# A change to a kernel

A Trainium2 kernel in Tile. Each change is traced through the code before it is run; then its result is given, and at the end why.

## The inputs

From the reference program:

~~~python
kernel_name = 'mk_cond_resid_d1_seqx_r2_324d77'
_drawn_inputs = setup_inputs
def setup_inputs(seed: int=0):
    np.random.seed(seed)
    _w = jnp.asarray
    def _rec_inputs():
        import jax
        import jax.numpy as jnp
        _rk = jax.random.key(seed)
        x = 7.22e-05 + 1 * jax.random.normal(jax.random.fold_in(_rk, 1), (16, 512, 1024), jnp.float32)
        _lenS = 512 - jax.random.randint(jax.random.fold_in(_rk, 7), (16,), 0, max(1, 512 // 4) + 1, jnp.int32)
        _lenS2 = 512 - jax.random.randint(jax.random.fold_in(_rk, 8), (16,), 0, max(1, 512 // 4) + 1, jnp.int32)
        cond_2048 = jax.random.bernoulli(jax.random.fold_in(_rk, 11), 0.5063, (16, 1024)).astype(jnp.float32)
        return (x, cond_2048)
    x, cond_2048 = _rec_inputs()
    def _L0_cond_setup():
        import jax, jax.numpy as jnp
        import numpy as np
        NH = 8
        NEG = -1e+30
        key = jax.random.key(seed)
        k1, k2, k3, k4 = jax.random.split(key, 4)
        B, D, T = (4, 512, 1024)
        x = jax.random.normal(k1, (B, D, T), dtype=jnp.float32)
        mask = jax.random.randint(k2, (B, T), 0, 2).astype(jnp.float32)
        lim = float(np.sqrt(6.0 / (D + D)))
        Wq = jax.random.uniform(k3, (D, D), dtype=jnp.float32, minval=-lim, maxval=lim)
        Wo = jax.random.uniform(k4, (D, D), dtype=jnp.float32, minval=-lim, maxval=lim)
        return {'x': x, 'mask': mask, 'Wq': Wq, 'Wo': Wo}
    _L0_cond_all = _L0_cond_setup()
    _L0_cond_in = {k: v for k, v in _L0_cond_all.items() if k in ('Wq', 'Wo')}
    del _L0_cond_all
    return {'x': x, 'cond_2048': cond_2048, 'L0_cond_Wq': _L0_cond_in['Wq'], 'L0_cond_Wo': _L0_cond_in['Wo']}
def setup_inputs(seed=0):
    import zlib
    import numpy as np
    out = dict(_drawn_inputs(seed))
    spreads = {}
    factors = {}
    for name, (base, spread) in spreads.items():
        noise = np.random.default_rng([zlib.crc32(name.encode()), seed]).standard_normal(out[name].shape)
        drawn = base * np.exp(spread * noise) if base else spread * noise
        out[name] = jnp.asarray(drawn.astype(out[name].dtype))
    for name, factor in factors.items():
        out[name] = (out[name] * factor).astype(out[name].dtype)
    return out
~~~

## The kernel

This version passes the check below. Parts that the changes do not touch are left out, as marked.

~~~python
from contextlib import ExitStack, contextmanager
import numpy as np
import concourse.bacc as bacc
import concourse.bass as bass
import concourse.tile as tile
from concourse import mybir
from concourse.bass_utils import run_bass_kernel_spmd
from concourse.masks import make_identity
F32 = mybir.dt.float32
F32R = mybir.dt.float32r
F16 = mybir.dt.float16
I32 = mybir.dt.int32
AF = mybir.ActivationFunctionType
ALU = mybir.AluOpType
AX = mybir.AxisListType
PS = bass.MemoryType.PSUM
P = 128
D = 512
T = 1024
H = 8
DK = 64
NP = H // 2
DC = D // P
TB = T // P
SCALE = 0.125
# ... lines 26 to 29 left out
HG = H // 2
# ... lines 31 to 38 left out
HPO = 300
FIRST = {544: 40, 528: 54, 512: 0}
class Fast:
    def __init__(self, ctx, tc, x, x_nat, mask_t, wq_t, wo_t, out):
        self.tc, self.nc = tc, tc.nc
        self.x, self.x_nat, self.out = x, x_nat, out
        self.B = B = x.shape[0] // T
        self.wide = [512 if b in (0, B - 2, B - 1) else C if b < 5 else 528 for b in range(B)]
        self.kept = [C if b < B - 2 else 512 for b in range(B)]
        pool = lambda name, bufs, **k: ctx.enter_context(tc.tile_pool(name=name, bufs=bufs, **k))
        self.const = pool("const", 1)
        self.one = pool("one", 1)
        self.dram = pool("dram", 8, space=bass.MemoryType.DRAM)
        self.ps_m = pool("ps_m", 2, space=PS)
        self.begun = ExitStack()
        self.ps_0 = self.begun.enter_context(tc.tile_pool(name="ps_0", bufs=2, space=PS))
        self.ps_w = self.begun.enter_context(tc.tile_pool(name="ps_w", bufs=1, space=PS))
        self.context_out, self.left, self.read, self.spots, self.spot_reads = None, [], [], False, []
        self.main = lambda: pool("ps_s", 1, space=PS).tile([P, 6, 512], F32, tag="s", name="pss")
# ... lines 58 to 64 stand in the diff
        self.src = {"q": wq_t, "o": wo_t}
        self.setup(mask_t)
    def sb(self, shape, dt, tag, bufs=1):
        return self.one.tile(shape, dt, tag=tag, bufs=bufs, name=tag)
    def pm(self, shape):
        return self.ps_m.tile(shape, F32, tag="m", name="pm")
    def setup(self, mask_t):
        nc, const = self.nc, self.const
        B = self.B
        fixed = self.fixed = lambda name, shape, dt=F32: const.tile(shape, dt, name=name)
        self.mt = fixed("mt", [P, B, TB])
        nc.sync.dma_start(out=self.mt, in_=mask_t)
        self.tri = fixed("tri", [P, P], F16)
# ... lines 78 to 80 left out
        self.on16 = fixed("on16", [P, P], F16)
        nc.vector.memset(self.on16, 1.0)
        def iota(name, shape, pattern, base=0, mult=0, dt=F32):
            t = fixed(name, shape, dt)
# ... lines 85 to 89 left out
        self.kk_kept = fixed("kk_kept", [P, NB - 1])
        for k, first in ((0, P), (4, C)):
            nc.gpsimd.iota(self.kk_kept[:, k:k + 4], pattern=[[P, 4]], base=first, channel_multiplier=0,
# ... lines 93 to 95 left out
        self.ident = fixed("ident", [P, P])
        make_identity(nc, self.ident)
        self.slot5 = iota("slot5", [P, 5], [[P, 5]], 0, 1)
        self.row = iota("row", [P, C - NMIN], [[1, C - NMIN]], NMIN, 0)
        self.n = fixed("n", [P, B])
        self.lo = fixed("lo", [P, B, TB], F16)
        self.oht = fixed("oht", [P, B, TB, NB], F16)
        self.hit = fixed("hit", [P, B, 5])
        self.npad = fixed("npad", [P, B])
        self.ok = fixed("ok", [P, B])
        self.cap = fixed("cap", [P, B])
# ... lines 107 to 110 left out
        self.given16 = fixed("given16", [P, B, TB], F16)
        self.act16 = fixed("act16", [P, B, TB], F16)
        self.rank = fixed("rank", [P, B])
        self.least = fixed("least", [P, 1])
        self.base = fixed("base", [P, B])
        self.first_row = fixed("first_row", [1, B], I32)
        self.qt = fixed("qt", [P, 2, HG, CT])
        self.number = iota("number", [P, B], [[1, B]], 0, 0)
        self.place = iota("place", [P, B], [[1, B]], -1, 0)
# ... lines 120 to 127 stand in the diff
            nc.gpsimd.memset(t[:, :, self.wide[0]:self.wide[0] + 2], 0.0)
        self.rcol = [fixed("rcol%d" % k, [P, P]) for k in range(2)]
# ... lines 130 to 138 stand in the diff
        nc.vector.tensor_reduce(self.low, self.ident.rearrange("p (r k t) -> p k r t", r=HG, k=2)[:, 1], AX.XY, ALU.add)
        self.sign = fixed("sign", [P, 1])
        nc.vector.tensor_scalar(self.sign, self.low, -2.0, 1.0, ALU.mult, ALU.add)
    def load(self, name, c, half=None, after=None):
        if name not in self.w:
            self.w[name] = tuple(self.fixed("w" + name + k, [P, DC, D], F16) for k in "hl")
        cols = slice(0, D) if half is None else slice(half * D // 2, (half + 1) * D // 2)
        raw = self.sb([P, D], F32, *(("xa", 13) if name == "q" else ("xi", 8)))[:, cols]
# ... lines 147 to 156 left out
    def order(self):
        nc, B = self.nc, self.B
        mh = self.given16
        nc.vector.tensor_scalar(mh, self.mt, 0.5, None, ALU.is_gt)
        pn = self.pm([P, B])
        for j in range(TB):
            nc.tensor.matmul(pn, lhsT=self.on16, rhs=mh[:, :, j], start=(j == 0), stop=(j == TB - 1))
        key = self.fixed("key", [P, B])
        nc.vector.scalar_tensor_tensor(key, pn, 32.0, self.number, ALU.mult, ALU.add)
        self.key = key
        nc.vector.tensor_reduce(self.least, key, AX.X, ALU.min)
# ... lines 168 to 170 left out
        with nc.allow_low_precision(reason="one of the terms is 0 or 1, the others are 0"):
            nc.vector.tensor_reduce(self.act16[:, 0], each, AX.X, ALU.add)
    def ranks(self):
        nc, B, key = self.nc, self.B, self.key
        more = self.sb([P, B, B], F16, "c", 4)
        nc.vector.tensor_tensor(more, key.unsqueeze(1).broadcast_to([P, B, B]), key.unsqueeze(2).broadcast_to([P, B, B]), ALU.is_gt)
        nc.vector.tensor_reduce(self.rank, more, AX.X, ALU.add)
    def placed(self, b0, b1):
        B, n = self.B, b1 - b0
# ... lines 180 to 183 left out
    def permute(self, b0, b1):
        nc, B, n = self.nc, self.B, b1 - b0
        at, mh = self.placed(b0, b1), self.given16
        each = self.sb([P, n, TB, B], F16, "hl", 2)
        nc.vector.tensor_tensor(each, at.unsqueeze(2).broadcast_to([P, n, TB, B]),
                                mh.rearrange("p b j -> p j b").unsqueeze(1).broadcast_to([P, n, TB, B]), ALU.mult)
        with nc.allow_low_precision(reason="one of the terms is 0 or 1, the others are 0"):
            nc.vector.tensor_reduce(self.act16[:, b0:b1], each, AX.X, ALU.add)
    def sources(self, b0, b1):
        nc, B, n = self.nc, self.B, b1 - b0
        base = self.base[:, b0:b1]
        who = self.placed(b0, b1)
        nc.vector.tensor_tensor(who, who, self.number.unsqueeze(1).broadcast_to([P, n, B]), ALU.mult)
        nc.vector.tensor_reduce(base, who, AX.X, ALU.add)
        nc.vector.tensor_copy(self.first_row[:, b0:b1], base[0:1, :])
        nc.vector.tensor_scalar(base, base, float(T), None, ALU.mult)
# ... lines 200 to 202 left out
    def slots(self, b0, b1):
        nc = self.nc
        B = b1 - b0
# ... lines 206 to 219 left out
        with self.tc.high_priority(offset=HPO):
            reads = [nc.vector.tensor_copy(n, pn),
# ... lines 222 to 243 left out
    def slots_of(self, b):
        nc = self.nc
        n = self.n[:, b:b + 1]
        mb = self.act16[:, b]
        whole, half = self.sb([P, 8, TB], F32, "c", 4), self.sb([P, TB, 2 * NB], F16, "c", 4)
        free, sign, put, base, slot, hi, far, lo = (whole[:, k] for k in range(8))
        ge, oh = half[:, :, :NB - 1], half[:, :, NB:]
        nc.vector.tensor_scalar(free, mb, -1.0, 1.0, ALU.mult, ALU.add)
        nc.vector.tensor_scalar(sign, mb, 2.0, -1.0, ALU.mult, ALU.add)
        nc.vector.tensor_tensor(put, self.tok, free, ALU.mult)
        pn = self.pm([P, 1])
        for j in range(TB):
            nc.tensor.matmul(pn, lhsT=self.on16, rhs=mb[:, j:j + 1], start=(j == 0), stop=(j == TB - 1))
        pr = self.pm([P, TB])
        nc.tensor.matmul(pr, lhsT=self.tri, rhs=mb, start=True, stop=False)
        for s in range(1, TB):
            self.pe = nc.tensor.matmul(pr[:, s:], lhsT=self.on16, rhs=mb[:, :TB - s], start=False, stop=(s == TB - 1)).ins
        nc.vector.tensor_copy(n, pn)
        nc.vector.scalar_tensor_tensor(base, free, n, put, ALU.mult, ALU.add)
        if b == 0:
            who = self.base[:, 0:1]
            nc.vector.scalar_tensor_tensor(who, n, -32.0, self.least, ALU.mult, ALU.add)
            nc.vector.tensor_copy(self.first_row[:, 0:1], who[0:1, :])
            nc.vector.tensor_scalar(who, who, float(T), None, ALU.mult)
        nc.vector.tensor_tensor(slot, sign, pr, ALU.mult)
        nc.vector.tensor_tensor(slot, slot, base, ALU.add)
        nc.vector.tensor_tensor(ge, slot.unsqueeze(2).broadcast_to([P, TB, NB - 1]),
                                self.kk_kept.unsqueeze(1).broadcast_to([P, TB, NB - 1]), ALU.is_ge)
        nc.vector.scalar_tensor_tensor(far, ge[:, :, 4], float(5 * P - C), slot, ALU.mult, ALU.add)
        nc.vector.tensor_reduce(hi, ge, AX.X, ALU.add)
        nc.vector.scalar_tensor_tensor(lo, hi, -float(P), far, ALU.mult, ALU.add)
        ol = self.st[b]["ol"] = self.sb([P, TB, P], F16, "tmp", 2)
        nc.vector.tensor_tensor(oh, hi.unsqueeze(2).broadcast_to([P, TB, NB]),
                                self.ionb.unsqueeze(1).broadcast_to([P, TB, NB]), ALU.is_equal)
        for j in range(TB):
            nc.vector.tensor_scalar(ol[:, j], self.io128, lo[:, j:j + 1], None, ALU.is_equal)
            if j == 2:
                nc.vector.tensor_tensor(self.oht[:, b], oh, self.tok.unsqueeze(2).broadcast_to([P, TB, NB]), ALU.mult)
# ... lines 282 to 284 left out
    def facts_sums(self, b0, b1):
        nc = self.nc
        B = b1 - b0
# ... lines 288 to 300 left out
        nc.vector.tensor_reduce(e, mb, AX.X, ALU.add)
# ... lines 302 to 304 left out
    def facts_end(self, b0, b1):
        nc = self.nc
        B = b1 - b0
# ... lines 308 to 311 left out
        with self.tc.high_priority(offset=HPO):
            self.seen(nc.vector.tensor_scalar(t, pe, float(T), None, ALU.is_equal))
# ... lines 314 to 320 left out
    def index(self, b):
# ... lines 322 to 330 left out
        self.seen(i)
        i = s["at"] = i.ins
        with self.behind(i):
# ... lines 334 to 339 left out
            A = s["A"] = self.wide[b]
# ... lines 341 to 345 left out
    def behind(self, *ins):
        with ExitStack() as st:
            for i in ins:
                st.enter_context(self.tc.issue_after(i))
            yield
    def once(self, dma, after):
        if after is not None:
            self.tc.add_manual_dep(dma.ins, after.name,
                                   mybir.DependencyInfo(mybir.DependencyClass.Sync, mybir.DependencyReason.DATA),
                                   reason="other transfers come first")
    def warm(self, n):
        t = self.ps_w.tile([P, 4, P], F32, tag="av", name="warm")
        with self.behind(self.pe):
            for _ in range(n):
                i = self.nc.tensor.matmul(t, lhsT=self.on16, rhs=self.on16.unsqueeze(1).broadcast_to([P, 4, P]), start=True, stop=True).ins
        self.pe = i
    def spot(self, n):
        return self.ps[:, 5, :n] if self.spots else self.pm([P, n])
    def spotted(self, i):
        if self.spots:
            self.other_banks(i.ins, *self.left)
        return i
    def seen(self, *reads):
        if self.spots:
            for i in reads:
                self.other_banks(i.ins, *self.left)
                self.spot_reads.append(i.ins)
    def needs(self, i, *others):
        for o in others:
            self.tc.add_manual_dep(i, o.name, mybir.DependencyInfo(mybir.DependencyClass.Sync, mybir.DependencyReason.DATA),
                                   reason="the same banks")
    def other_banks(self, i, *others):
        for o in others:
            self.tc.declare_no_dep(i, o, reason="other banks")
    def post(self, transfer, before=None, urgent=True):
        if self.paced:
# ... lines 382 to 386 left out
    def later(self, f):
        if self.paced:
# ... lines 389 to 391 left out
    def issue(self):
        line = self.urgent or self.spare
        if line:
            before, transfer = line.pop(0)
# ... lines 396 to 401 left out
    def rows(self, idx, tile):
        n = idx.shape[0]
        with self.behind(*self.pool):
            dma = self.nc.gpsimd.indirect_dma_start(out=tile[:n], out_offset=None, in_=self.x,
                                                    in_offset=bass.IndirectOffsetOnAxis(ap=idx, axis=0))
        self.once(dma, self.beat)
# ... lines 408 to 411 left out
    def gather_now(self, b, j):
        s = self.st[b]
        if j < 4:
            s["xa"].append(self.rows(s["idx"][:, j:j + 1], self.sb([P, D], F32, "xa", 13)))
        else:
            s["xt"] = self.rows(s["idx"][:s["A"] - 512, 4:5], self.sb([P, D], F32, "xt"))
    def start(self, b):
        s = self.st[b] = {"xa": [], "xx": [], "v": [], "c": [], "nm": [], "corr": [], "xm": []}
        s["ms2"] = self.sb([P, 2 * DC], F32, "ms2", 4)
    def source(self, b):
        self.st[b]["row"] = self.nc.values_load(self.first_row[0:1, b:b + 1], engines=[mybir.EngineType.SP], min_val=0,
                                                max_val=self.B - 1, skip_runtime_bounds_check_because="a rank's batch is one of all")
    def load_half(self, b, k, after=None):
        c, h = k // 2, k % 2
        if k == 0:
            self.source(b)
        t = self.sb([P, C], F32, "p", 12)[:, :T // 2]
        src = self.x_nat[bass.ds(self.st[b]["row"], 1), c * P:(c + 1) * P, h * T // 2:(h + 1) * T // 2].rearrange("o p t -> (o p) t")
        self.once(self.nc.sync.dma_start(out=t, in_=src), after)
        self.st[b]["xm"].append(t)
    def sum_half(self, b, k):
        s = self.st[b]
        with self.behind(*self.exp):
            self.nc.scalar.activation(s["xm"][k], s["xm"][k], AF.Copy, accum_out=s["ms2"][:, k:k + 1])
    def sum_all(self, b, c, other):
        s = self.st[b]
        if not other:
            return self.sum_half(b, c)
        with self.behind(self.last_hl), self.nc.allow_low_precision(reason="float32"):
            self.nc.vector.tensor_reduce(s["ms2"][:, c:c + 1], s["xm"][c], AX.X, ALU.add)
    def load_all(self, b, c, after=None):
# ... lines 443 to 448 left out
    def xsplit(self, dst, src, scaled=False):
        nc = self.nc
        with self.tc.high_priority(offset=HPO):
# ... lines 452 to 468 left out
        nc, B = self.nc, self.B
# ... lines 470 to 478 left out
    def xt(self, b, k):
        nc, s = self.nc, self.st[b]
        A = s["A"]
        n = P if k < 4 else A - 512
        if n:
            x = s["xa"][k] if k < 4 else s["xt"]
            if b == 0:
                pt = self.ps_0.tile([P, 2, D], F32, tag="s", name="pss")[:, 0, :DC * n].rearrange("p (c n) -> p c n", c=DC)
            else:
                pt = self.pm([P, DC, n])
            for c in range(DC):
                self.pe = nc.tensor.transpose(pt[:, c, :], x[:n, c * P:(c + 1) * P], self.ident[:n, :n]).ins
            self.last_xt = self.pe
            self.xsplit((slice(None), slice(None), slice(k * P, k * P + n)), pt)
            self.last_xs = self.xs
        if k == 4 and b:
            if b == 1 or b > 2 and A < self.wide[b - 1] and b not in self.extra:
                at = A + (b > 1)
                for t in (self.xh, self.xl):
                    nc.gpsimd.memset(t[:, :, at:at + 1], 0.0)
            for o, col in [(o, A + 1) for o in [self.extra.get(b)] if o is not None] + [(b, A)] * (b not in self.extra.values()):
                ms = self.sb([P, DC], F32, "ms", 2)
                m = self.st[o]["ms2"].rearrange("p (c h) -> p c h", h=2)
                if b == 1:
                    nc.vector.tensor_tensor(ms, m[:, :, 0], m[:, :, 1], ALU.add)
                nc.vector.tensor_scalar(ms, ms if b == 1 else self.st[o]["ms2"][:, :DC], SX / T, None, ALU.mult)
                self.xsplit((slice(None), slice(None), col), ms, True)
    def query(self, b, e, g):
        nc, s = self.nc, self.st[b]
        if e == 0 and g == 0:
            s["q"] = self.sb([P, DC, CQ], F32, "q")
        A = s["A"]
        cols = slice(0, A // 2) if g == 0 else slice(A // 2, A + 2)
        pq = self.pm([P, A // 2 + 2])[:, :cols.stop - cols.start]
        wh, wl = self.w["q"]
        k = 0
        for c in range(DC):
            for w, xx in ((wh, self.xh), (wh, self.xl), (wl, self.xh)):
                self.beat = nc.tensor.matmul(pq, lhsT=w[:, c, e * P:(e + 1) * P], rhs=xx[:, c, cols],
                                             start=(k == 0), stop=(k == 3 * DC - 1)).ins
                k += 1
        with self.tc.high_priority(offset=HPO):
            nc.scalar.activation(s["q"][:, e, cols], pq, AF.Copy, scale=1.0 / (SX * SW))
        if g:
            q = s["q"][:, e, NMIN:A]
            nc.vector.tensor_tensor(q, q, s["hr"], ALU.mult)
            if b in self.extra:
                o = self.st[self.extra[b]]
                if e == 0:
                    o["mq"] = self.sb([P, DC], F32, "mq", 5)
                nc.vector.tensor_scalar(o["mq"][:, e:e + 1], s["q"][:, e, A + 1:A + 2], SX, None, ALU.mult)
                o["mqs"] = e + 1
    def qsplit(self, b, e):
        nc, s = self.nc, self.st[b]
        A = s["A"]
        q = s["q"][:, e, :A]
        full = self.sb([P, 3, C], F16, "hl", 2)
        hl = full[:, :, :A]
        nc.vector.tensor_copy(hl[:, 0, :], q)
        nc.vector.tensor_tensor(hl[:, 1, :], q, hl[:, 0, :], ALU.subtract)
        self.last_hl = nc.vector.tensor_copy(hl[:, 2, :], hl[:, 0, :]).ins
        S = C if A > 512 else A
        if A < S:
            nc.vector.tensor_copy(full[:, :, A:], full[:, :, 512:A])
            hl = full
        xx = self.sb([P, 4, C], F16, "xx", 5)[:, :, :S]
        def spread():
            lo, up = slice(0, DK), slice(DK, P)
            nc.sync.dma_start(out=xx[lo, 0:2, :], in_=hl[lo, 0:2, :])
            nc.sync.dma_start(out=xx[up, 0:2, :], in_=hl[lo, 1:3, :])
            nc.sync.dma_start(out=xx[lo, 2:4, :], in_=hl[up, 0:2, :])
            self.last_xx = nc.sync.dma_start(out=xx[up, 2:4, :], in_=hl[up, 1:3, :]).ins
        self.later(spread)
        s["xx"].append(xx)
    def squares(self, v, dst, act=False, first=False):
        nc = self.nc
        sq = self.sb([P, H, DK], F32, "tmp", 2)[:, :v.shape[1]]
        if act:
            i = nc.scalar.activation(sq, v, AF.Square).ins
            if first:
                self.exp = [i]
        else:
            nc.vector.tensor_tensor(sq, v, v, ALU.mult)
        nc.vector.tensor_reduce(dst, sq, AX.X, ALU.add)
    def value(self, b, e):
# ... lines 564 to 570 stand in the diff
            else:
                for h in range(2):
                    nc.tensor.matmul(pv[:, k, h * DK:(h + 1) * DK], lhsT=s["xx"][e][:, 2 * h, k * P:(k + 1) * P],
                                     rhs=self.two, start=True, stop=True)
        v = self.sb([P, 4, P], F32, "v", 6)
        with self.tc.high_priority(offset=HPO):
            nc.scalar.copy(v, pv)
        s["v"].append(v)
        self.squares(v.rearrange("p k (h d) -> p (k h) d", h=2), s["sd"][:, e, :], e < 2 if b == 0 else e == 0, b == 0)
# ... lines 580 to 585 left out
    def value_tail(self, b, g):
# ... lines 587 to 591 left out
        pv = self.pm([P, 2, P])
        for k in range(2):
            nc.tensor.transpose(pv[:, k, :], q[:, k].rearrange("p r t -> p (r t)"), self.ident)
        v = self.sb([P, HG, DK], F32, "tmp", 2)
        split = lambda t: t.rearrange("p (k h) d -> p k h d", h=2)
        nc.vector.tensor_tensor(split(v), pv.rearrange("p k (h d) -> p k h d", h=2),
                                self.par.unsqueeze(1).unsqueeze(3).broadcast_to([P, 2, 2, DK]), ALU.mult)
        self.squares(v, s["sdt"][:, HG * g:HG * g + HG], g == (b > 0), b == 0)
        t = self.sb([P, 2, HG, DK], F32R, "vt", 3)
# ... lines 601 to 607 left out
    def shift(self, b, g):
        self.peaks(b, g)
        self.top(b, g)
        self.bottom(b, g)
    def peaks(self, b, g):
        nc, s = self.nc, self.st[b]
        hs = slice(HG * g, HG * g + HG)
        sm = self.smcol[g][:, :HG]
        nc.vector.tensor_reduce(sm.rearrange("p (e h) -> p e h", h=2),
                                s["sd"][:, 2 * g:2 * g + 2, :].rearrange("p e (k h) -> p e h k", h=2), AX.X, ALU.max)
        if s["A"] > 512:
            nc.vector.tensor_tensor(sm, sm, s["sdt"][:, hs], ALU.max)
    def top(self, b, g):
        nc, s = self.nc, self.st[b]
        pt = self.spot(P)
        self.spotted(nc.tensor.transpose(pt, self.smcol[g], self.ident))
        m = s["m"] = self.sb([P, 1], F32, "m", 2)
        with self.tc.high_priority(offset=HPO):
            self.seen(nc.vector.tensor_reduce(m, pt, AX.X, ALU.max))
    def bottom(self, b, g):
        nc, s = self.nc, self.st[b]
        m = s["m"]
        pb = self.spot(HG)
        s["at"] = self.spotted(nc.tensor.matmul(pb, lhsT=m.broadcast_to([P, P]), rhs=self.ident[:, :HG], start=True, stop=True)).ins
        nm = self.sb([P, HG + 1], F32, "nm", 4)
        with self.tc.high_priority(offset=HPO):
            self.seen(nc.vector.tensor_scalar(nm[:, :HG], pb, -SCALE, None, ALU.mult))
        t = self.sb([P, HG], F32, "nq", 2)
        nc.vector.tensor_tensor(t, nm[:, :HG], self.quad, ALU.mult)
        s["top"] = nc.vector.tensor_reduce(nm[:, HG:], t, AX.X, ALU.add).ins
        okm = self.sb([P, HG], F32, "okm")
        nc.vector.tensor_scalar(okm, nm[:, :HG], -MMAX, None, ALU.is_ge)
        nc.vector.scalar_tensor_tensor(okm, nm[:, :HG], -MMIN, okm, ALU.is_le, ALU.mult)
        ok1 = self.sb([P, 1], F32, "ok1")
        nc.vector.tensor_reduce(ok1, okm, AX.X, ALU.min)
        nc.vector.tensor_tensor(self.ok[:, b:b + 1], self.ok[:, b:b + 1], ok1, ALU.mult)
        corr = self.sb([P, HG + 1], F32, "corr", 6)
        nc.scalar.activation(corr, nm, AF.Exp)
        nc.vector.tensor_scalar(corr, corr, self.npad[:, b:b + 1], None, ALU.mult)
        s["nm"].append(nm)
        s["corr"].append(corr)
# ... lines 649 to 654 left out
    def tail_scores(self, b, p):
        nc, s = self.nc, self.st[b]
        A = s["A"]
        CH = A // 2
        if True:
            pt = self.ps[:, 0:2]
            for a in range(2):
                for g in range(2):
                    for r in range(HG):
                        xx, k = s["xx"][2 * p + r // 2], r % 2
                        self.beat = nc.tensor.matmul(pt[r * CT:(r + 1) * CT, g, :CH], lhsT=xx[:, 2 * k, 512:C],
                                                     rhs=xx[:, 2 * k + a, g * CH:(g + 1) * CH],
                                                     start=(a == 0), stop=(a == 1)).ins
                        self.other_banks(self.beat, self.left[0], self.left[3])
            t = self.sb([P, C], F32, "p", 12)[:, :A]
            self.left.append(nc.scalar.activation(t.rearrange("p (g c) -> p g c", g=2), pt[:, :, :CH], AF.Exp,
                                                  bias=s["nm"][p][:, HG:], scale=SCALE, accum_out=s["zt"][:, p:p + 1]).ins)
# ... lines 672 to 682 left out
    def scores(self, b, p, u):
        nc, s = self.nc, self.st[b]
        A = s["A"]
# ... lines 686 to 690 left out
        first = FIRST[A]
        places = [(k, 2 * u + i, first + (2 * k + i) * A) for k in range(2) for i in range(2)]
        last = []
        out = self.context_out
# ... lines 695 to 712 left out
        for n, (c0, c1, w, x) in enumerate(calls):
            with self.behind(*last), self.tc.high_priority(offset=HPO if n else 0):
                m = nc.tensor.matmul(flat[:, c0:c1], lhsT=w, rhs=x, start=banks[n] not in banks[:n], stop=banks[n] not in banks[n + 1:])
            if out and banks[n] < 4:
                self.other_banks(m.ins, out)
            elif out and banks[n] not in banks[:n]:
                self.needs(m.ins, out)
            self.other_banks(m.ins, *self.spot_reads)
            if alone and self.left:
                own = (1, 2, 3, 0)[banks[n]]
                if banks[n] not in banks[:n]:
                    self.needs(m.ins, self.left[own])
                self.other_banks(m.ins, *(e for k, e in enumerate(self.left) if k != own))
            elif n == 0 and self.left:
# ... lines 727 to 732 stand in the diff
        ps = {}
        for j in done:
            k, i, at = places[j]
            t = self.sb([P, C], F32, "p", 12)[:, :A]
            e = nc.scalar.activation(t, flat[:, at:at + A], AF.Exp, bias=s["nm"][p // 2][:, p % 2 * 2 + k:p % 2 * 2 + k + 1],
                                     scale=SCALE, accum_out=s["z"][:, 2 * p + k, i:i + 1]).ins
            self.other_banks(e, *self.spot_reads)
            self.exp = [e]
            self.left.append(e)
            if alone:
                self.other_banks(e, *(m for m, bank in zip(mms, banks) if bank != j))
            ps[k, i] = t
        if alone:
            self.left = [self.left[done.index(j)] for j in (3, 0, 1, 2)]
        s.setdefault("p", {}).setdefault(p, {}).update(ps)
    def attend(self, b, p, after=None):
        nc, s = self.nc, self.st[b]
        A = s["A"]
        CH = A // 2
        ps = s["p"].pop(p)
        pav = self.ps[:, 4:6, 240:240 + CH]
        first = []
        exps = self.left if after else []
        for g in (1, 0):
            cols = slice(g * CH, (g + 1) * CH)
            for i in range(3, -1, -1):
                for k in (1, 0):
                    with self.behind(*(first or ([after] if after else []))), self.tc.high_priority(offset=HPO):
                        mm = nc.tensor.matmul(pav[k * DK:(k + 1) * DK, g], lhsT=s["v"][p][:, i, k * DK:(k + 1) * DK],
                                              rhs=ps[k, i][:, cols], start=(i == 3), stop=(i == 0 and A == 512))
                    self.other_banks(mm.ins, *exps[(1 - g) * (self.reach > 512):])
                    if g == 0 and i == 3 and self.reach > 512:
                        self.needs(mm.ins, *exps[:1])
                    first = first or [mm.ins]
        self.pend = b, p, pav, exps
        self.spot_reads = []
    def attend_tail(self):
        b, p, pav, exps = self.pend
        exps = exps and self.left
        nc, s = self.nc, self.st[b]
        A = s["A"]
        CH = A // 2
        for g in (1, 0):
            for k in range(2 if A == C else 1 if A > 512 else 0):
                with self.tc.high_priority(offset=HPO):
                    mm = nc.tensor.matmul(pav[:, g], lhsT=s["vt"][p // 2][:, k, p % 2 * 2:p % 2 * 2 + 2, :],
                                          rhs=s["pt"][:, p % 2, g * CH:(g + 1) * CH], start=False, stop=(k == 1 or A < C))
                self.other_banks(mm.ins, *exps[1 - g:])
        c = self.sb([P, C], F32, "c", 4)
        with self.tc.high_priority(offset=HPO):
            self.context_out = nc.scalar.copy(c[:, :A].rearrange("p (g c) -> p g c", g=2), pav).ins
# ... lines 784 to 787 left out
    def recip_sums(self, b, p):
# ... lines 789 to 796 left out
        for h in range(2 if n else 0):
            q = (2 * p + h) % HG
            rows = slice(q * CT, q * CT + n)
            nc.vector.tensor_tensor(m[:n, h, 4:5], s["zt"][rows, g:g + 1], corr[rows, HG:], ALU.subtract)
# ... lines 801 to 803 left out
    def recip_rows(self, b, p):
        nc, s = self.nc, self.st[b]
        spot = self.spots and p == 3
        pt = self.spot(P) if spot else self.pm([P, P])
        i = nc.tensor.transpose(pt, self.rcol[p % 2], self.ident)
# ... lines 809 to 811 left out
        with self.tc.high_priority(offset=HPO):
            i = nc.vector.tensor_copy(rr, pt[:10])
            self.seen(*[i] * spot)
# ... lines 815 to 817 left out
        A = s["A"]
# ... lines 819 to 823 left out
    def norm_part(self, b, p, cols):
        nc, s = self.nc, self.st[b]
        c = s["c"][p][:, cols]
        self.once(nc.vector.tensor_tensor(c, c, s["rb"][p][:, cols], ALU.mult), self.beat)
# ... lines 828 to 834 left out
    def norm(self, b, p):
# ... lines 836 to 847 left out
        for k, o in enumerate(self.told.get(b, []) if p == NP - 1 else [], len(group) * CT):
# ... lines 849 to 852 left out
        A = s["A"]
# ... lines 854 to 856 left out
        self.once(nc.vector.tensor_tensor(c[:, :A], c[:, :A], s["rb"][p], ALU.mult), self.beat)
# ... lines 858 to 878 left out
    def project(self, b, i, *part):
# ... lines 880 to 882 left out
        with self.tc.high_priority(offset=HPO):
            read = self.plus(x, po)
# ... lines 885 to 893 left out
    def project_tail(self, b, *part):
# ... lines 895 to 897 left out
        told = self.told[b]
# ... lines 899 to 924 left out
    def scatter_now(self, idx, x):
        with self.behind(*(() if self.pool and self.pool[0] in self.scatters else self.pool)):
            dma = self.nc.gpsimd.indirect_dma_start(out=self.out, out_offset=bass.IndirectOffsetOnAxis(ap=idx, axis=0),
                                                    in_=x, in_offset=None)
        self.once(dma, self.beat)
# ... lines 930 to 934 left out
    def last(self, b):
# ... lines 936 to 940 left out
        self.paced = False
        s = self.st[b]
        self.spots = False
        pos = [self.pm([P, D])] + [self.ps[:, k, :] for k in range(3)]
# ... lines 945 to 948 left out
        with self.behind(self.recip):
# ... lines 950 to 957 left out
        self.read = []
# ... lines 959 to 965 left out
    def run(self, flag):
        B = self.B
        L = lambda f, *a: lambda: f(*a)
# ... lines 969 to 972 left out
        def xt(n):
            return [(0.45, L(self.xt, n, c)) for c in range(4)] + [(0.25, L(self.xt, n, 4))]
        def query(n, e, g):
            u = [(1.37, L(self.query, n, e, g))]
            return u + [(0, L(self.qsplit, n, e))] if g else u
        def value(n, e):
            return [(0.45, L(self.value, n, e))]
# ... lines 980 to 985 left out
        self.told = {}
# ... lines 987 to 990 left out
        for i, e in enumerate(ends):
# ... lines 992 to 994 left out
            if e < B - 1:
                tails[e + 1] = e
                past = sum(self.told.values(), [])
                self.told[e] = [o for o in range(B) if o not in past and (o <= e + 1 or o == self.extra.get(e + 1))]
        assert sorted(sum(self.told.values(), [])) == list(range(B)) and sum(rests.values(), []) == list(range(B))
# ... lines 1000 to 1003 left out
        for c in range(DC):
            self.load("q", c, 1)
        halves = [self.split("q", c, h) for h in range(2) for c in range(DC)]
        wide = []
# ... lines 1008 to 1042 stand in the diff
        def wide_rest(c):
            with self.behind(self.last_hl):
                wide[c]()
# ... lines 1046 to 1084 stand in the diff
                free, sums, rows, third, tail, rest = {}, [], [], [], [], []
                if b:
                    sums, rows, third = [(0, L(self.recip_sums, o, 3))], [(0.1, L(self.recip_rows, o, 3))], [(0, L(self.norm, o, 3))]
                if n < B:
                    if b in tails:
                        free[0] = [L(self.late, o, 4)]
                        tail = [(2.6, L(self.project_tail, o))] + [(0, L(self.spread, x)) for x in rests[b] if x in self.told[o]]
                    for x in rests.get(b, []):
                        free.setdefault(0, []).extend(L(self.late, x, j) for j in range(5, 9))
                        rest += [(0, L(self.rest, x, j)) for j in range(5, 9)]
                    early = [(0, L(self.spread, x)) for x in rests.get(b, []) if b not in tails or x not in self.told[o]]
# ... lines 1096 to 1098 left out
                pk, tp, bt = ((lambda o, g, f=f, c=c: [(c, L(f, o, g))]) for f, c in ((self.peaks, 0), (self.top, 0.1), (self.bottom, 0.1)))
                new = [g for g in groups if b == g[0] - 2], [g for g in groups if b == g[0] - 1]
                turn = [(0.1, L(self.recip_rows, b, 1))]
                if n < B:
                    q, x, v = (lambda e, g: query(n, e, g)), xt(n), (lambda e: [(0.25, L(self.value, n, e))])
# ... lines 1104 to 1110 left out
                    if b:
                        pre = [(0, L(f, *g)) for g in new[0] for f in (self.permute, self.active)]
                        post = [(0.3, L(self.slots, *g)) for g in new[0]] + [(0, L(self.facts_sums, *g)) for g in new[1]]
                        end = [(0.1, L(self.facts_end, *g)) for g in new[1]]
                        plan = {(0, 0): sums + x[:2], (0, 1): x[2:4],
                                (3, 0): rows + x[4:] + q(0, 0) + second, (3, 1): pre + q(0, 1) + carry, (4, 0): value(b, 3),
# ... lines 1117 to 1120 left out
                                (14, 1): rest + pk(n, 0), (16, 0): P_(2) + take[3:], (16, 1): q(3, 0) + tp(n, 0) + q(3, 1),
                                (17, 0): bt(n, 0) + v(2) + tc(1) + [(0, L(self.means, n))]}
                        carry = P_(3)
                    else:
# ... lines 1125 to 1131 stand in the diff
                                (11, 0): hot + q(1, 1) + turn,
                                (12, 0): tc(0) + v(0) + rng[:2] + q(2, 0), (13, 0): index + q(2, 1),
                                (14, 0): tv(0) + rng[2:] + take[:3], (14, 1): v(1) + pk(n, 0),
                                (16, 0): q(3, 0) + tp(n, 0) + q(3, 1) + take[3:], (16, 1): bt(n, 0),
                                (17, 0): v(2) + tc(1) + [(0, L(self.means, n))]}
                else:
# ... lines 1138 to 1140 left out
                    free[0] = come[0]
                    for c, l in zip(come[1:] + [[]], leave):
                        free[0] += c + l
                    plan = {(0, 0): sums + [(0, L(self.spread, x)) for x in rests[b]], (1, 1): second, (3, 0): rows + carry + value(b, 3) + pk(b, 1),
                            (7, 0): third + tp(b, 1) + P_(0) + bt(b, 1), (11, 0): P_(1), (13, 0): P_(2), (14, 1): [(0, self.ranges)],
                            (16, 1): P_(3)}
                if b in (1, 2):
                    plan[12, 1] += [(0, L(range_w, " oq"[b], c)) for c in range(DC)]
                if b == 0:
                    for c in range(DC):
                        free.setdefault(3 * c + 3, []).append(lambda c=c: self.load("o", c, None, self.beat))
                        free.setdefault((9, 10, 16, 17)[c], []).append(L(wide_high, c))
                if b == 1:
                    for c in range(DC):
                        free.setdefault(c, []).append(L(wide_rest, c))
# ... lines 1156 to 1158 left out
                for k, x in enumerate([x for x in (b + 2, self.extra.get(b + 2)) if x is not None and x < B]):
# ... lines 1160 to 1163 left out
                    for c in range(DC):
                        at = 3 * c + k + (0 if b else 4)
                        free.setdefault(at, []).append(L(self.load_all, x, c) if b else lambda x=x, c=c: self.load_all(x, c, self.beat))
                        free.setdefault(at + (2 if b + 2 in self.extra else 4), []).append(L(self.sum_all, x, c, b == 0 and x == 1))
                def fill(st, half):
                    for _, f in plan.get((st, half), []):
                        f()
                for st, (p, i) in enumerate(S):
                    soon, self.soon = self.soon, []
                    for f in soon + free.get(st, []):
# ... lines 1174 to 1177 left out
                    if i == 0:
                        for f in todo:
                            f(self.last_xt if p == 0 and b + 1 < B else self.beat)
# ... lines 1181 to 1185 left out
                    for _ in range(1 + (i in (0, 2, 3)) if b < B - 2 else -(-len(self.urgent + self.spare) // (N - st))):
                        self.issue()
                    fill(st, 1)
                    if i == 3:
                        todo.append(lambda after=None, b=b, p=p: self.attend(b, p, after))
                        if p < 3:
                            free.setdefault(st + 1, []).append(L(self.recip_sums, b, p))
                            if p != 1 or n == B:
                                free.setdefault(st + 2, []).append(L(self.recip_rows, b, p))
                            if p < 2:
                                free.setdefault(min(st + 8, N - 1), []).append(L(self.norm, b, p))
                self.st.pop(b - 4, None)
            stack.close()
        bad = self.const.tile([1, 1], F32, name="bad")
        self.nc.vector.tensor_reduce(bad, self.ok[0:1, :], AX.X, ALU.add)
        self.nc.vector.tensor_scalar(flag, bad, -1.0, float(B), ALU.mult, ALU.add)
def general_batch(tc, pools, consts, b, x, mask, out):
    nc = tc.nc
    big, wrk, small, ps_s, ps_t, ps_o = pools
    ident, wq, wo = consts
    bs = bass.ds(b, 1)
    xt = big.tile([P, TB, D], F32, name="g_xt")
    nc.sync.dma_start(out=xt, in_=x[bs].rearrange("o (j p) d -> p (o j) d", p=P))
    cm = big.tile([P, T], F32, name="g_cm")
# ... lines 1210 to 1213 left out
    neg = big.tile([P, T], F32, name="g_neg")
    nc.vector.tensor_scalar(neg, cm, -1.0, -NEG, ALU.add, ALU.mult)
    xT = big.tile([P, DC, T], F32, name="g_xT")
# ... lines 1217 to 1279 left out
def general(tc, x, mask, wq_t, wo_t, out, B):
# ... lines 1281 to 1283 left out
    with ExitStack() as c:
# ... lines 1285 to 1288 left out
        ident = k.tile([P, P], F32, name="g_ident")
# ... lines 1290 to 1296 left out
def attention_kernel(tc, x, x_nat, mask_t, mask, wq_t, wo_t, out):
    nc = tc.nc
    B = x.shape[0] // T
    with tc.tile_pool(name="flag", bufs=1) as fp:
# ... lines 1301 to 1305 left out
        with tc.If(bad > 0):
            first = nc.vector.memset(flag, 0)
            for i in fast.scatters:
                tc.add_manual_dep(first.ins, i.name, mybir.DependencyInfo(mybir.DependencyClass.Sync, mybir.DependencyReason.DATA),
# ... lines 1310 to 1312 left out
    B = x.shape[0]
# ... lines 1314 to 1329 left out
    B, d, t = x.shape
    return np.ascontiguousarray(np.transpose(r.results[0]["y_out"].reshape(B, t, d), (0, 2, 1)))
~~~

## The check

Each version is built for the chip and then run in the instruction-level simulator with its race detector on. The run must end, and the outputs must be finite and agree with the reference within bounds. A version can fail by a data race, a semaphore race, a deadlock, NaN or inf, wrong values, a read of memory that it has not written, or a refusal by the build. The simulator fills memory that was never written with NaN and refuses most reads of bytes that still belong to an earlier tile. Tile gives a tile its slot at its first write; tiles of one tag take their slots in the order in which the code first writes them, while other ready work may be reordered; a deadlock over slots is found when the kernel is built.

## Change 1, to the kernel above

~~~diff
--- before.py
+++ after.py
@@ -58,7 +58,7 @@
         self.st = {}
         self.scatters = []
         self.exp, self.pool = [], []
-        self.paced, self.beat = False, None
+        self.paced, self.beat, self.between = False, None, {}
         self.urgent, self.spare = [], []
         self.soon = []
         self.w, self.raw = {}, {}
@@ -120,8 +120,6 @@
         nc.gpsimd.memset(self.place[:, 0:1], float(B - 1))
     def setup2(self):
         nc, fixed = self.nc, self.fixed
-        self.quad = fixed("quad", [P, HG])
-        nc.vector.tensor_reduce(self.quad, self.ident.rearrange("p (r t) -> p r t", r=HG), AX.X, ALU.add)
         self.xh = fixed("xh", [P, DC, CQ], F16)
         self.xl = fixed("xl", [P, DC, CQ], F16)
         for t in (self.xh, self.xl):
@@ -130,9 +128,13 @@
         self.smcol = [fixed("smcol%d" % k, [P, P]) for k in range(2)]
         for t in self.rcol + self.smcol:
             nc.gpsimd.memset(t, 0.0)
+        self.big = fixed("big", [P, self.B + 2 * DC])
+    def setup3(self):
+        nc, fixed = self.nc, self.fixed
+        self.quad = fixed("quad", [P, HG])
+        nc.vector.tensor_reduce(self.quad, self.ident.rearrange("p (r t) -> p r t", r=HG), AX.X, ALU.add)
         self.two = fixed("two", [P, DK], F16)
         nc.vector.tensor_tensor(self.two, self.ident[:, :DK], self.ident[:, DK:], ALU.add)
-        self.big = fixed("big", [P, self.B + 2 * DC])
         self.par = fixed("par", [P, 2])
         nc.vector.tensor_tensor(self.par, self.quad[:, 0:2], self.quad[:, 2:4], ALU.add)
         self.low = fixed("low", [P, 1])
@@ -564,7 +566,7 @@
         nc, s = self.nc, self.st[b]
         if e == 0:
             s["sd"] = self.sb([P, DC, H], F32, "sd")
-        pv = self.pm([P, 4, P])
+        pv = self.pm([P, 4, P]) if b or e > 1 else self.ps_0.tile([P, 2, D], F32, tag="s", name="pss")[:, 0].rearrange("p (k n) -> p k n", k=4)
         for k in range(4):
             if b == 0:
                 nc.tensor.transpose(pv[:, k, :], s["q"][:, e, k * P:(k + 1) * P], self.ident)
@@ -727,6 +729,8 @@
                 self.needs(m.ins, *self.left)
             last = [m.ins]
             mms.append(m.ins)
+            if n in self.between:
+                self.between.pop(n)()
         self.beat = last[0]
         self.left, self.context_out, self.reach = [], None, A
         done = sorted(range(4), key=lambda j: len(banks) - banks[::-1].index(j)) if alone else (3, 0, 1, 2)
@@ -1008,35 +1012,41 @@
         def wide_high(c):
             with self.behind(*self.exp):
                 wide.append(self.split("o", c))
+        stack = ExitStack()
+        stack.enter_context(self.tc.manual_schedule(engines={mybir.EngineType.PE}))
         with self.tc.high_priority(offset=HPO):
             self.order()
             self.slots_of(0)
-        self.warm(5)
+        self.warm(7)
         self.index(0)
         for j in range(4):
             self.gather(0, j)
-        self.warm(13)
         with self.behind(self.st[0]["at"], self.pe):
             for f in halves:
                 f()
-            self.ranks()
-            self.permute(1, 2)
+            with self.tc.high_priority(offset=HPO):
+                self.ranks()
+                self.permute(1, 2)
             self.setup2()
         for i in range(DC):
             self.load_half(0, i)
-        for k in range(3):
-            with self.behind(self.pe):
-                self.xt(0, k)
-            self.warm(2)
-            if k == 2:
-                for i in range(DC, 2 * DC):
-                    self.load_half(0, i, self.pe)
-        def slots1():
-            with self.behind(self.pe):
-                self.sources(1, 2)
-                self.slots_of(1)
+        self.warm(12)
+        sums0 = [(0, L(self.sum_half, 0, k)) for k in range(2 * DC)]
+        for _, f in sums0[:4]:
+            f()
+        self.xt(0, 0)
+        with self.tc.high_priority(offset=HPO):
+            self.slots_of(1)
+        self.setup3()
+        self.warm(1)
+        self.xt(0, 1)
+        self.warm(2)
+        self.xt(0, 2)
+        for i in range(DC, 2 * DC):
+            self.load_half(0, i, self.pe)
         def index1():
             with self.behind(self.last_xs):
+                self.sources(1, 2)
                 self.index(1)
                 self.facts_sums(0, 2)
         g1 = [(0, L(self.gather, 1, j)) for j in range(5)]
@@ -1046,39 +1056,36 @@
         def range_w(name, c):
             with self.behind(self.last_hl):
                 self.range_w(name, c)
-        def shift0():
-            with self.tc.high_priority(offset=HPO):
-                self.shift(0, 0)
-        first = query(0, 0, 0) + xt(0)[3:] + [(0, slots1)] + query(0, 1, 0) + query(0, 0, 1)
-        sums0 = [(0, L(self.sum_half, 0, k)) for k in range(2 * DC)]
-        split1 = query(0, 1, 1)[1:]
-        first += sums0[:4] + value(0, 0) + query(0, 1, 1)[:1] + [(0, index1)]
-        first += value(0, 1) + split1 + sums0[4:] + query(0, 2, 0) + g1[:2] + query(0, 2, 1)[:1]
+        first = query(0, 0, 0) + xt(0)[3:] + query(0, 1, 0) + [(0, index1)] + sums0[4:6] + query(0, 0, 1)
+        first += query(0, 1, 1) + sums0[6:] + value(0, 0) + value(0, 1) + query(0, 2, 0) + query(0, 2, 1)[:1] + g1
         first += [(0, L(self.sources, 2, B))]
-        first += [(0, shift0)]
         for _, f in first:
             f()
-        with self.behind(self.st[0]["top"]):
-            for _, f in query(0, 2, 1)[1:]:
-                f()
-        first_top = self.st[0]["top"]
         self.begun.close()
         self.ps = self.main()
+        def largest():
+            with self.tc.high_priority(offset=HPO):
+                self.peaks(0, 0)
+                self.top(0, 0)
+        def told():
+            with self.tc.high_priority(offset=HPO):
+                self.bottom(0, 0)
+            with self.behind(self.st[0]["top"]):
+                self.qsplit(0, 2)
+        self.between = {1: largest, 5: told}
         def apart(f, *a):
             def run():
-                with self.behind(first_top):
+                with self.behind(self.st[0]["top"]):
                     f(*a)
             return run
         self.paced = True
         groups = [(2, 4), (4, 8), (8, 11), (11, B - 2), (B - 2, B)]
         todo, carry = [], []
         if True:
-            stack = ExitStack()
             for b in range(B + 1):
                 o, n = b - 1, b + 1
                 if b == 0:
                     self.spots = True
-                    stack.enter_context(self.tc.manual_schedule(engines={mybir.EngineType.PE}))
                 if b == B:
                     self.last(o)
                     break
@@ -1125,7 +1132,7 @@
                         pre = [(0, L(f, *g)) for g in new[0] for f in (self.permute, self.active)]
                         post = [(0.3, L(self.slots, *g)) for g in new[0]]
                         rng0 = [(0, apart(self.range_x, 0, c)) for c in range(DC)]
-                        plan = {(0, 0): g1[2:] + query(0, 3, 0) + value(0, 2) + rng0,
+                        plan = {(0, 0): query(0, 3, 0) + value(0, 2) + rng0,
                                 (3, 0): query(0, 3, 1) + [(0.1, L(self.facts_end, 0, 2))] + x[:1] + value(0, 3) + pk(b, 1),
                                 (5, 0): x[1:4], (5, 1): x[4:],
                                 (7, 0): pre + tp(b, 1) + q(0, 0) + bt(b, 1) + q(0, 1), (8, 1): q(1, 0) + post,
~~~

### Trace

1. The hunks, in order.
- `__init__`: adds the dict `self.between`.
- `setup2`: `quad` leaves, `big` is declared here; the new `setup3` takes `quad`, `two`, `par`, `low`, `sign` (pool `const`).
- `value`: for b=0, e=0 and 1, `pv` comes from `ps_0`, tag "s", a [P,2,D] tile, first half viewed as [P,4,128].
- `scores`: after matmul n, the hook `between[n]` runs once.
- `run`, prologue: `manual_schedule` for PE starts earlier; `warm` counts become 7, 12, 1, 2; `sums0[:4]` and `slots_of(1)` move ahead, `setup3` is called after `slots_of(1)`; `sources(1, 2)` moves into `index1`; the list `first` is reordered and takes all five gathers of batch 1.
- `shift(0, 0)` and `qsplit(0, 2)` move into the hooks `largest` (n=1) and `told` (n=5).
- The old `stack` and the old `manual_schedule` entry go.
- `plan[0, 0]` loses `g1[2:]`.

2. Are the `setup3` constants written before their first reads? `setup3` is traced after `slots_of(1)`. `quad` is read in `bottom`, `par` in `value_tail`, `two` only in the `else` branch of `value` (b > 0). All of these are traced later. `setup2` keeps only memsets and declarations, so it needs none of them.

3. Is the new `pv` legal? D=512 fp32 is 2048 bytes, so `[:, 0]` is one bank and four transposes of 128 columns fill it. Tag "s" has two slots of two banks; the prologue total stays ps_m 2 + ps_0 4 + ps_w 1 = 7 of 8 banks. Writes on the tag run xt(0,0), (0,1), (0,2), (0,3), value(0,0), value(0,1). Each slot is freed by `xsplit` or by `nc.scalar.copy(v, pv)`, traced directly after its writer. Both calls precede `self.begun.close()`; `value(0, 2)` and `value(0, 3)` have e > 1 and take `pm`. The closed pool is never asked for a tile.

4. Does `slots_of(1)` need `sources(1, 2)` first? It reads `act16[:, 1]`, written by `permute(1, 2)` earlier. It touches `self.base` only under `if b == 0`. `sources(1, 2)` now sits ahead of `self.index(1)`, so `base[:, 1]` is written before it. The move is sound.

5. Do the five gathers fit tag "xa" (13 slots)? The four `load("q", ...)` raw tiles are consumed by `halves`. Batch 0 takes four tiles, read by xt(0,0..3) and again by `project`; batch 1 takes four plus one "xt" tile. `wide[0]` is 512, so `xt(0, 4)` has n=0 and batch 0 holds no "xt" tile. No slot cycle forms here.

6. Is `s["nm"][0]` present when `scores` needs it? `wide[0]`=512 and `FIRST[512]`=0 give places at columns 0, 512, 1024, 1536: banks 0 to 3 of `self.ps`. `told` runs after matmul 5 and appends `nm` in `bottom`. The Exp activations that read `s["nm"][p // 2]` are traced after the loop. The list `calls` is left out; the test `banks[n] not in banks[n + 1:]` shows several matmuls per bank, so index 5 exists with two per bank. The list entry is there in time, and `told` sets `s["top"]` before any `apart` call of `plan[0, 0]`.

7. Where do the hooks write in PSUM? In the old code `shift0` ran in `first`, with `self.spots` False, so `spot` returned `self.pm([P, n])`, a fresh tile. Now the hooks run inside the loop after `self.spots = True`, and `spot` returns `self.ps[:, 5, :n]`. `top` transposes into bank 5, columns 0 to 127, and VectorE reads them with `tensor_reduce(m, pt, ...)`. `bottom` writes bank 5, columns 0 to 3, and VectorE reads them with `tensor_scalar(nm[:, :HG], pb, ...)`.

8. Which dependencies are dropped around those accesses? `spotted` and `seen` call `other_banks(i.ins, *self.left)`. In the first `scores` call `self.left` is still `[]`, so nothing is dropped there. `seen` appends each VectorE read to `spot_reads`. Matmul n ≥ 2 then declares no dependency on the `top` read, n ≥ 6 on the `bottom` read, and each Exp on both. These pairs touch banks 0 to 3 against bank 5, which the Trainium skill, "PSUM — Partial Sum Buffer", describes as clean: different engines collide only within one bank and quadrant.

9. Do the bank-5 accesses stay ordered among themselves? The `top` transpose precedes its read by a plain read-after-write. The `bottom` matmul takes `lhsT=m.broadcast_to([P, P])`, and `m` is the output of that read, so it starts after the read ends. A later bank-5 writer is `attend(0, 0)`, into `self.ps[:, 4:6, 240:240 + CH]`. Its `other_banks` names only Exp instructions, and its `rhs` is `ps[k, i]`, made by an Exp whose bias is `nm`, the output of the `bottom` read. That chain closes the write-after-read.

10. Do the inserted PE instructions break an open accumulation group? The same page states that a first matmul clears the written-bits of its own bank only. The transpose and the `start=True` matmul target bank 5, while the open groups lie in banks 0 to 3. `attend` opens its bank-5 groups later with `start=(i == 3)`. Partial sums survive.

11. Can the fixed PE order deadlock? PE order is mm0, mm1, transpose, mm2 to mm5, `bottom` matmul, mm6 onward. The transpose waits on `peaks`, which reads `sd[:, 0:2]` from value(0,0) and value(0,1) in the prologue. `m` waits on the transpose only. The chain `with self.behind(*last)` runs forward. In the prologue, PE follows trace order: `warm(12)`, xt(0,0), the `slots_of(1)` matmuls, and so on, each waiting on work traced earlier. `load_half(0, i, self.pe)` waits on xt(0,2), and `sums0[4:]` follow it. Tag "m" has two slots: `pn` and `pr` of `slots_of(1)` are released by VectorE reads that need no later PE work. No cycle appears.

12. Is `s["xx"]` complete when read? `qsplit(0, 2)` now runs with `self.paced` True, so `spread` goes through `later`, whose paced branch is left out; `s["xx"].append(xx)` is immediate. `xx[2]` serves pair p=2, many stages on, and `value(0, 2)` for b=0 reads `s["q"]`, which `query(0, 2, 1)` wrote in `first`. With A=512, S=A and only columns 0 to 511 are copied. The order xx0, xx1, xx2, xx3 holds, since `query(0, 3, 1)` is at stage 3.

13. Are the token sums complete? `sums0[:4]`, `[4:6]` and `[6:]` cover k=0 to 7 once each. The first four follow the four loads; the rest follow the second loop of `load_half`, so `s["xm"][k]` exists at each call. Eight tiles fit tag "p" with 12 slots, and all are consumed in the prologue.

14. Weighing. No printed line gives a certain fault. The riskiest new access is the bank-5 write and VectorE read of `self.ps` in the middle of the first `scores` call, closed by `return self.ps[:, 5, :n]` lying outside banks 0 to 3 and by the `m` and `nm` data chains. A PSUM race from a dropped dependency ranks first among the remaining possibilities, a deadlock under the longer fixed PE order second. The forecast is that the version passes.

Verdict before the run: it passes the check (chance of passing: 66 in 100).

### Result

The version read memory that it had not written, or went out of bounds.

~~~text
RuntimeError: Attempt to read data for sbuf tensor nm_620 (id: 112) accessed memory that's uninitialized
~~~

## Trying a fix

The message says that an instruction read part of the SBUF tile nm_620 before it was written; it names no reader. In `bottom`, the `tensor_scalar` that reads `pb` also writes `nm[:, :HG]`. Change 1 calls `bottom(0, 0)` from hook `told`, with `self.spots` True, so `seen` puts that instruction in `spot_reads`. After the loop, each Exp takes its bias from this `nm`, yet `self.other_banks(e, *self.spot_reads)` drops its dependency on the writer. That removes the bias's read-after-write together with the bank dependency. Step 8 judged only the banks. Previously `shift0` ran with `spots` False. A repair can keep this one edge in `scores`; leaving the read out of `spot_reads` would also tie the matmuls to it. The `m` and `rr` reads feed no Exp bias.

~~~diff
--- before.py
+++ after.py
@@ -419,5 +419,5 @@
             s["xt"] = self.rows(s["idx"][:s["A"] - 512, 4:5], self.sb([P, D], F32, "xt"))
     def start(self, b):
-        s = self.st[b] = {"xa": [], "xx": [], "v": [], "c": [], "nm": [], "corr": [], "xm": []}
+        s = self.st[b] = {"xa": [], "xx": [], "v": [], "c": [], "nm": [], "made": [], "corr": [], "xm": []}
         s["ms2"] = self.sb([P, 2 * DC], F32, "ms2", 4)
     def source(self, b):
@@ -634,5 +634,7 @@
         nm = self.sb([P, HG + 1], F32, "nm", 4)
         with self.tc.high_priority(offset=HPO):
-            self.seen(nc.vector.tensor_scalar(nm[:, :HG], pb, -SCALE, None, ALU.mult))
+            made = nc.vector.tensor_scalar(nm[:, :HG], pb, -SCALE, None, ALU.mult)
+            self.seen(made)
+            s["made"].append(made.ins.name)
         t = self.sb([P, HG], F32, "nq", 2)
         nc.vector.tensor_tensor(t, nm[:, :HG], self.quad, ALU.mult)
@@ -741,5 +743,5 @@
             e = nc.scalar.activation(t, flat[:, at:at + A], AF.Exp, bias=s["nm"][p // 2][:, p % 2 * 2 + k:p % 2 * 2 + k + 1],
                                      scale=SCALE, accum_out=s["z"][:, 2 * p + k, i:i + 1]).ins
-            self.other_banks(e, *self.spot_reads)
+            self.other_banks(e, *(r for r in self.spot_reads if r.name != s["made"][p // 2]))
             self.exp = [e]
             self.left.append(e)
~~~

Each Exp keeps its edge to the `tensor_scalar` that fills its own bias, matched by name and by `p // 2`, the index that also picks `nm`; the other exemptions stay. No tile is added. The restored edge waits on the `bottom` matmul, which precedes matmul 6 on PE and needs no Exp of that call, so a cycle is unlikely. What remains is a second fault behind this one, in the longer fixed PE order or in left-out lines. Chance of passing: 82 in 100.

The patched version passed the check.

The run confirms that restoring the Exp's edge to the writer of its bias is enough for the check; the patched version was not run on a chip. The patch cures the fault and gives up no part of the change; the only wait it restores is the one that each bias needs. The three hunks were tested together, and the claim that leaving the read out of `spot_reads` would tie the matmuls to it was not tested. The printed code shows one other place to mend: `bottom`, where its read could be kept out of `spot_reads`.

## Why change 1 failed

The deciding rule comes from the code and the runs: `other_banks` calls `declare_no_dep` on two instructions, and that drops the edge between them for their SBUF operands too, not for the PSUM banks alone.

Before the change, `spots` was False when `shift0` ran, so `seen` recorded nothing. Later reads do enter the list. `attend` clears it with `self.spot_reads = []`, but the place of that call among the `scores` calls turns on left-out lines, so why those entries did no harm is not shown.

The Trainium skill, "Trainium Architecture — The Big Picture", states that engines synchronize only through semaphores, so ScalarE on a chip could take a stale bias (not run).

The trace in hindsight. Step 8 reached the pair and dismissed it: "and each Exp on both. These pairs touch banks 0 to 3 against bank 5". It compared PSUM banks and did not set the output operand of the `bottom` read beside the bias operand of the Exp.

Step 9 then relied on the dropped edge: "an Exp whose bias is `nm`, the output of the `bottom` read. That chain closes the write-after-read". The link had been removed, so that chain closed nothing; no printed line of `attend` drops the direct edge from the `bottom` read to its matmuls. Step 14's appeal to the `nm` chain was false too, and its "No printed line gives a certain fault" overlooked `self.other_banks(e, *self.spot_reads)`. The patched version restores the link. Step 6 checked that the Python list entry existed, not that its bytes were written.

Step 5 counted four raw "q" tiles, while `halves` has eight entries, so likely eight. The deadlock ranked second in step 14 did not appear in the patched version, which passed.

To carry over. When a move puts an instruction into a list passed to `declare_no_dep`, list all operands of both instructions in each new pair, outputs and bias pointers included, and look for tiles, besides the PSUM tile that the declaration is meant for, where one instruction writes bytes that the other reads or writes. Each such pair needs another chain of waits that orders it, or must keep its edge.
